# Masked cross-attention block followed by a top-2 mixture-of-experts feed-forward

A Trainium2 kernel in raw Bass, and a series of changes to it. Each change is traced through the code, then its result is given.

The kernel runs two phases, each engine following its own instruction stream. In `batches`, the tensor engine forms attention scores, probabilities times values and numbered projection jobs, while the scalar engine applies Exp and copies, and the vector engine takes maxima, normalises and computes the top-2 gates. The sync queue moves Q, K and outputs through DRAM, and the gpsimd queue scatters routing records into `table`. In `tiles`, 71 expert tiles pass through a four-slot ring: gather records and tokens, transpose, two matmuls around Gelu, then an accumulating scatter into `out`. Counting semaphores order the engines and the DMAs, and explicit drains order dependent instructions on the vector engine.

## The inputs

The reference program's inputs, by name, type and shape:

~~~text
x: float32 [8, 512, 256]
ctx_1024: float32 [8, 512, 256]
mask_Bx1x1xS2_bf1: bool [8, 1, 1, 512]
L0_xattn_Wq: float32 [256, 256]
L0_xattn_Wk: float32 [256, 256]
L0_xattn_Wv: float32 [256, 256]
L0_xattn_Wo: float32 [256, 256]
L0_ffn_Wg: float32 [256, 8]
L0_ffn_W1: float32 [8, 256, 1024]
L0_ffn_b1: float32 [8, 1024]
L0_ffn_W2: float32 [8, 1024, 256]
L0_ffn_b2: float32 [8, 256]
~~~

## The kernel

This version passes the check below. Parts that the changes do not touch are left out, as marked.

~~~python
from contextlib import ExitStack
import concourse.bass as bass
from concourse import mybir
F32 = mybir.dt.float32
F32R = mybir.dt.float32r
I32 = mybir.dt.int32
U32 = mybir.dt.uint32
U8 = mybir.dt.uint8
ALU = mybir.AluOpType
ACT = mybir.ActivationFunctionType
AX = mybir.AxisListType.X
P = 128
NB, T, D = 8, 512, 256
NH, DH = 16, 16
G = 4
NG = NH // G
QT = T // P
KD = D // P
E, FF = 8, 1024
KF = FF // P
CAP = 2 * 2 * NB * T // E
REGION = NB * T
NREG = 2 * E
NTOK = NB * T
TILES = (2 * NTOK - E) // P + E
LEAD = 6
STEPS = NG * QT
SCALE = DH ** -0.5
EPS = 1e-5
BIG = 3e38
RING = 4
SROWS, TROWS = 96, 98
JOBS = {0: ["T0n", "T1n"], 1: ["V1"], 2: ["R1"], 3: ["Q0n"], 4: ["K0n"], 5: ["K1n"], 6: ["R2"], 7: ["Q1n"],
        8: ["O0p"], 9: ["O1p"], 10: ["R3"], 11: ["V0n"], 12: ["U0p", "U1p"], 13: ["Lp"], 14: ["R0n"],
        15: ["Pp"]}
AHEAD = ["T0n", "T1n", "Q0n", "K0n", "K1n", "Q1n", "V0n", "R0n"]
NORM_STEPS = [4, 5, 6, 10]
FIRST, MID, LAST, TAIL = range(4)
def jobs_of(kind):
    if kind == TAIL:
        return ["O0p", "O1p", "U0p", "U1p", "Lp", "Pp"]
    return [n for j in sorted(JOBS) for n in JOBS[j]
            if not (kind == FIRST and n[-1] == "p") and not (kind == LAST and n[-1] == "n")]
PER = len(jobs_of(MID))
def number(b, kind, name):
    before = len(AHEAD) + (0 if kind == FIRST else len(jobs_of(FIRST)) - PER)
    if kind == TAIL:
        return before + (NB - 1) * PER + len(jobs_of(LAST)) + jobs_of(kind).index(name)
    return before + b * PER + jobs_of(kind).index(name)
def build(nc, x, ctxT, mask, WqT, WkT, WvT, WoT, Wg, W1, b1, W2, b2, out):
    with ExitStack() as ctx:
        def sem(name):
            return ctx.enter_context(nc.semaphore(name))
        place = [nc.sbuf_base + (-nc.sbuf_base) % 64]
        ctx.enter_context(nc.sbuf_tensor("arena", [P, (nc.sbuf_usable_end - place[0]) // 4 - 16], F32))
        def at(name, shape, dt=F32):
            n = 1 if dt == U8 else 4
            for s in shape[1:]:
                n *= s
            t = nc.alloc_sbuf_tensor_at(name, shape, dt, offset=place[0])
            place[0] += n + (-n) % 32
            return t
        b1r = at("b1r", [P, E, FF])
# ... lines 64 to 70 left out
        mhalf = at("mhalf", [P, QT])
        expert_i = at("expert_i", [P, TILES], I32)
        rows_i = at("rows_i", [P, TILES + RING], I32)
        pick = at("pick", [P, TILES, 2])
        base = at("base", [P, 2, E])
        tio = at("tio", [P, TILES])
        pio = at("pio", [P, 1])
        eio = at("eio", [P, E])
        ex = at("ex", [P, 10, E])
        nint = at("nint", [P, E], I32)
        shared = place[0]
        X = at("X", [P, RING, D])
        meta_in = at("meta_in", [P, RING, 4])
        rowidx = at("rowidx", [P, RING], I32)
        XT = at("XT", [P, KD, P])
        hb = at("hb", [P, FF])
# ... lines 87 to 91 left out
        wcol = at("wcol", [P, 2])
        ffn_end = place[0]
        place[0] = shared
        wo_sb = at("wo_sb", [P, KD, D])
        big = nc.alloc_sbuf_tensor_at("big", [P, 2, TILES, E], F32, offset=place[0])
        tab = nc.alloc_sbuf_tensor_at("tab", [P, 10, TILES], F32, offset=place[0] + 4 * 2 * TILES * E)
        oN = at("oN", [P, 2, T])
        oT = at("oT", [P, 2, T])
        rb = at("rb", [P, 2, T])
        mask_f = nc.alloc_sbuf_tensor_at("mask_f", [NB, T], F32, offset=place[0])
        mask_u8 = nc.alloc_sbuf_tensor_at("mask_u8", [NB, T], U8, offset=place[0] + 4 * T)
        xR = at("xR", [P, QT, D])
        x1 = at("x1", [P, QT, D])
# ... lines 105 to 118 left out
        basis = at("basis", [P, 2, QT, E])
        place[0] = max(place[0], ffn_end)
        upto = place[0]
        W1s = at("W1s", [P, E, KD, FF])
        W2s = at("W2s", [P, E, KF, D])
        weights_end = place[0]
        place[0] = upto
        Qs = at("Qs", [TROWS, NG, G, T])
        Ks = at("Ks", [TROWS, NG, G, T])
        probs = at("probs", [P, 2, G, T])
        V = at("V", [P, QT, NH, 2 * DH])
# ... lines 130 to 133 left out
        xnT = at("xnT", [P, KD, T])
        cT = at("cT", [P, KD, T])
        Qhi = at("Qhi", [P, 2, T])
        Qlo = at("Qlo", [P, 2, T])
        Khi = at("Khi", [P, 2, T])
        Klo = at("Klo", [P, 2, T])
        oraw = at("oraw", [P, 2, T])
        negmax = at("negmax", [P, 2, G * QT])
        mhi = at("mhi", [G * QT, 2, P])
        mlo = at("mlo", [G * QT, 2, P])
        ast = at("ast", [P, QT, 6])
        mv1 = at("mv1", [P, QT, 2])
        r1 = at("r1", [P, QT])
        attention_end = place[0]
        fill0 = nc.alloc_sbuf_tensor_at("fill0", [P, NREG * REGION // P, 4], F32, offset=upto)
        assert max(weights_end, attention_end) <= nc.sbuf_usable_end - 64
        psMax = ctx.enter_context(nc.psum_tensor("psMax", [P, 2, 512], F32))
        psT = ctx.enter_context(nc.psum_tensor("psT", [P, 4, 512], F32))
        psO = ctx.enter_context(nc.psum_tensor("psO", [P, 512], F32))
        psM = ctx.enter_context(nc.psum_tensor("psM", [P, 512], F32))
        qd = nc.dram_tensor("qd", [3 * DH, NH, T], F32, kind="Internal").ap()
        kd = nc.dram_tensor("kd", [NB, 2 * DH + 1, NH, T], F32, kind="Internal").ap()
        od = nc.dram_tensor("od", [NH, 2 * DH, T], F32, kind="Internal").ap()
        rdend = nc.dram_tensor("rdend", [NH, T], F32, kind="Internal").ap()
        table = nc.dram_tensor("table", [NREG * REGION + P, 4], F32, kind="Internal").ap()
        h2d = nc.dram_tensor("h2d", [NTOK + P, D], F32, kind="Internal").ap()
        pool_step = sem("pool_step")
        sp_step = sem("sp_step")
        wload = sem("wload")
        bload = sem("bload")
        setup = sem("setup")
        vset = sem("vset")
        maskst = sem("maskst")
        xa_in = sem("xa_in")
        ct_in = sem("ct_in")
        xr_in = sem("xr_in")
        ln1_stat = sem("ln1_stat")
        ln1_rs = sem("ln1_rs")
        ln1 = sem("ln1")
        job_mm = sem("job_mm")
        job_rd = sem("job_rd")
        hi_done = sem("hi_done")
        filled = [sem(f"filled{g}") for g in range(NG)]
# ... lines 177 to 200 left out
        empty_st = sem("empty_st")
        scat = sem("scat")
        tiles_done = sem("tiles_done")
        w_in = sem("w_in")
        tio_done = sem("tio_done")
        rix = sem("rix")
        g_meta = [sem(f"g_meta{i}") for i in range(RING)]
        g_x = [sem(f"g_x{i}") for i in range(RING)]
        x_tr = sem("x_tr")
        x_trc = sem("x_trc")
        h_mm = sem("h_mm")
        h_b = sem("h_b")
        h_g = sem("h_g")
        h_tr = sem("h_tr")
        h_trc = sem("h_trc")
        h_trd = sem("h_trd")
        y_mm = sem("y_mm")
        y_done = sem("y_done")
        added = sem("added")
        def wait(eng, s, value):
            if not isinstance(value, int) or value > 0:
                eng.wait_ge(s, value)
        def batches(eng, body):
            body(0, FIRST)
            with eng.Fori(1, NB - 1) as b:
                body(b, MID)
            body(NB - 1, LAST)
        def tiles(eng, body):
            rounds = (TILES - 3) // RING
            body(0, 0, 0)
            with eng.Fori(0, rounds) as i:
                for u in range(1, RING + 1):
                    body(i * RING + u, u % RING, i + u // RING)
            for t in range(rounds * RING + 1, TILES):
                body(t, t % RING, t // RING)
        FILLS = 16 * 4
        STORES = 16 * 5
        ROWS4 = (lambda b: x[b].rearrange("(t p) d -> p t d", p=P))
        block = ctx.enter_context(nc.Block())
        @block.sync
        def _(sp):
            def store_parts(b, half):
                hs = slice(half * 8, half * 8 + 8)
                def put(dst, r, part):
                    sp.dma_start(dst[r:r + DH, hs, :].rearrange("d h n -> h d n"),
                                 part[:, half, :]).then_inc(stored[half], 16)
                put(qd, 0, Qhi)
                put(qd, DH, Qlo)
                put(qd, 2 * DH, Qhi)
                put(kd[b], 0, Khi)
                put(kd[b], DH, Klo)
            def fill(b, g):
                sp.sem_inc(sp_step, 1)
                sp.wait_ge(stored[g // 2], STORES * (b + 1))
                hs = slice(g * G, g * G + G)
                for r, src in ((0, qd[0:32, hs, :]), (32, qd[16:48, hs, :])):
                    sp.dma_start(Qs[r:r + 32, g, :, :], src).then_inc(filled[g], 16)
                for r, n in ((0, 32), (32, 33)):
                    sp.dma_start(Ks[r:r + n, g, :, :], kd[b][0:n, hs, :]).then_inc(filled[g], 16)
            def store_out(g):
                sp.dma_start(od[g * G:g * G + G, :, :].rearrange("h r n -> (h r) n"),
                             oraw[:, g % 2, :]).then_inc(o_out[g % 2], 16)
            def put_max(g):
                i = g % 2
                sp.dma_start(Qs[96:97, g, :, :], mhi[:, i, :]).then_inc(mrow[g], 16)
                sp.dma_start(Qs[97:98, g, :, :], mlo[:, i, :]).then_inc(mrow[g], 16)
            def out_load(n):
                sp.wait_ge(o_out[0], 32 * n)
                sp.wait_ge(o_out[1], 32 * n)
                sp.dma_start(den[:, :], od[:, DH, :].rearrange("h (a n) -> h a n", n=NH * T // P)).then_inc(den_in, 16)
                wait(sp, o_norm, 2 * (n - 1))
                for half in range(2):
                    sp.dma_start(oT[:, half, :], od[half * 8:half * 8 + 8, 0:DH, :]).then_inc(ot_in, 16)
            def den_back(n):
                sp.wait_ge(den_rd, n)
                sp.dma_start(rdend.rearrange("h (a n) -> h a n", n=NH * T // P), rden[:, :]).then_inc(den_st, 16)
                sp.wait_ge(den_st, 16 * n)
                for half in range(2):
                    sp.dma_start(rb[:, half, :], rdend[half * 8:half * 8 + 8].unsqueeze(1).to_broadcast(
                        [8, DH, T])).then_inc(rb_in, 16)
# ... lines 281 to 298 left out
            def body(b, kind):
                num = lambda name: number(b, kind, name)
                if kind != LAST:
                    sp.wait_ge(job_rd, num("T1n") + 1)
                    sp.dma_start(xA[:, :, :], ROWS4((b + 2) % NB)).then_inc(xa_in, 16)
                if kind != FIRST:
                    sp.wait_ge(st_mm, 32 * b)
                    fill(b, 3)
                    sp.wait_ge(o_copy, 4 * b)
                    store_out(3)
                if kind != LAST:
                    sp.wait_ge(job_rd, num("V1") + 1)
                    sp.dma_start(cT[:, :, :], ctxT[b + 1].rearrange("(k p) n -> p k n", p=P)).then_inc(ct_in, 16)
                if kind != FIRST:
                    out_load(b)
                sp.wait_ge(job_rd, num("R1") + 1)
                put_max(1)
                if kind != FIRST:
                    wait(sp, x1_done, 2 * (b - 1))
                    sp.dma_start(xR[:, :, :], ROWS4(b - 1)).then_inc(xr_in, 16)
                    den_back(b)
                    sp.wait_ge(ot_in, 32 * b)
                    sp.sem_inc(sp_step, 1)
                sp.wait_ge(o_copy, 4 * b + 1)
                store_out(0)
                if kind != LAST:
                    sp.wait_ge(job_rd, num("K0n") + 1)
                    sp.sem_inc(sp_step, 1)
                    sp.wait_ge(filled[1], FILLS * (b + 1))
                    store_parts(b + 1, 0)
                sp.wait_ge(job_rd, num("R2") + 1)
                put_max(2)
                if kind != LAST:
                    sp.wait_ge(st_mm, 32 * b + 8)
                    fill(b + 1, 0)
                    sp.wait_ge(job_rd, num("Q1n") + 1)
                    sp.wait_ge(filled[3], FILLS * (b + 1))
                    store_parts(b + 1, 1)
                    sp.wait_ge(st_mm, 32 * b + 16)
                    fill(b + 1, 1)
                sp.wait_ge(o_copy, 4 * b + 2)
                store_out(1)
                sp.wait_ge(job_rd, num("R3") + 1)
                put_max(3)
                if kind != LAST:
                    sp.wait_ge(st_mm, 32 * b + 24)
                    fill(b + 1, 2)
                sp.wait_ge(o_copy, 4 * b + 3)
                store_out(2)
                if kind != LAST:
                    sp.wait_ge(job_rd, num("R0n") + 1)
                    put_max(0)
            batches(sp, body)
            sp.wait_ge(o_copy, 4 * NB)
            store_out(3)
# ... lines 354 to 362 left out
        def _(pe):
            def scores_max(b, h, qt):
                g, hh = h // G, h % G
                if qt == 0 and hh == 0:
                    pe.wait_ge(filled[g], FILLS * (b + 1))
                wait(pe, max_rd, 4 * (NH * b + h) + qt - 1)
                nc.tensor.matmul(psMax[:, qt % 2, :], Qs[0:SROWS, g, hh, qt * P:(qt + 1) * P].bitcast(F32R),
                                 Ks[0:SROWS, g, hh, :].bitcast(F32R), start=True, stop=True).then_inc(smax_mm, 1)
            def scores_t(b, j, pair):
                g, kt = j // QT, j % QT
                if kt == 0 and pair == 0:
                    pe.wait_ge(mrow[g], 32 * (b + 1))
                wait(pe, exp_rd, 32 * b + 2 * j + pair - 1)
                for hh in (2 * pair, 2 * pair + 1):
                    last = nc.tensor.matmul(psT[:, hh, :], Ks[0:TROWS, g, hh, kt * P:(kt + 1) * P].bitcast(F32R),
                                            Qs[0:TROWS, g, hh, :].bitcast(F32R), start=True, stop=True)
                last.then_inc(st_mm, 1)
            def values(b, j):
                g, kt = j // QT, j % QT
                pe.wait_ge(exp_rd, 2 * (STEPS * b + j) + 2)
                if kt == 0:
                    wait(pe, o_copy, NG * b + g)
                for hh in range(G):
                    last = nc.tensor.matmul(psO[32 * hh:32 * hh + 32, :], V[:, kt, g * G + hh, :],
                                            probs[:, j % 2, hh, :], start=(kt == 0), stop=(kt == QT - 1))
                last.then_inc(pv_mm, 1)
            def job(b, kind, name, n=None):
                n = number(b, kind, name) if n is None else n
                wait(pe, job_rd, n)
                what = name[0]
                if what == "T":
# ... lines 394 to 398 left out
                elif what in "QK":
                    half = int(name[1])
                    w, src = (wq_sb, xnT) if what == "Q" else (wk_sb, cT)
                    if name[:2] == "K0":
                        pe.wait_ge(ct_in, 16 * (b + 2))
# ... lines 404 to 413 left out
                elif what == "R":
                    g = int(name[1])
                    nb = b + 1 if name[-1] == "n" else b
                    pe.wait_ge(max_rd, 4 * (NH * nb + G * g + G))
                    last = nc.tensor.transpose(psM[0:G * QT, 0:P], negmax[:, g % 2, :], ident[:, :])
# ... lines 419 to 449 left out
            for h in range(LEAD):
                for qt in range(QT):
                    scores_max(0, h, qt)
                if h == G - 1:
                    job(-1, FIRST, "R0n", len(AHEAD) - 1)
            def body(b, kind):
                names = jobs_of(kind)
                for j in range(STEPS):
                    h = j + LEAD
                    ahead = h < NH or kind != LAST
                    hb_ = b + h // NH
                    if ahead:
                        scores_max(hb_, h % NH, 0)
                    scores_t(b, j, 0)
                    if ahead:
                        scores_max(hb_, h % NH, 1)
                    scores_t(b, j, 1)
                    if ahead:
                        scores_max(hb_, h % NH, 2)
                    for name in JOBS.get(j, []):
                        if name in names:
                            job(b, kind, name)
                    if ahead:
                        scores_max(hb_, h % NH, 3)
                    if j > 0:
                        values(b, j - 1)
                    elif kind != FIRST:
                        values(b - 1, STEPS - 1)
# ... lines 478 to 481 left out
            def expert_of(t):
                return pe.value_load(expert_i[0:1, bass.ds(t, 1)], min_val=0, max_val=E - 1)
            def transpose_tokens(t, u, r):
                pe.wait_ge(g_x[u], 16 * (r + 1))
                wait(pe, x_trc, t)
                for k in range(KD):
                    last = nc.tensor.transpose(psM[:, k * P:(k + 1) * P], X[:, u, k * P:(k + 1) * P], ident[:, :])
                last.then_inc(x_tr, 1)
            def first_product(t, half, e):
                pe.wait_ge(x_trc, t + 1)
                wait(pe, h_b, 2 * t - 1 + half)
                for k in range(KD):
                    last = nc.tensor.matmul(psT[:, half, :], XT[:, k, :],
                                            W1s[:, bass.ds(e, 1), k, half * 512:(half + 1) * 512],
                                            start=(k == 0), stop=(k == KD - 1))
                last.then_inc(h_mm, 1)
            def transpose_hidden(t):
                for half, copied in enumerate((h_trc, h_trd)):
                    pe.wait_ge(h_g, 2 * t + half + 1)
                    wait(pe, copied, t)
                    for k in range(4):
                        c = 4 * half + k
                        last = nc.tensor.transpose(psT[:, 2 + half, k * P:(k + 1) * P], hg[:, c * P:(c + 1) * P],
                                                   ident[:, :])
                    last.then_inc(h_tr, 1)
            def second_product(t, u, e):
                wait(pe, y_done, t - 1)
                for half, copied in enumerate((h_trc, h_trd)):
                    pe.wait_ge(copied, t + 1)
                    for k in range(4):
                        c = 4 * half + k
                        last = nc.tensor.matmul(psMax[:, u % 2, 0:D], hT[:, c, :], W2s[:, bass.ds(e, 1), c, :],
                                                start=(c == 0), stop=(c == KF - 1))
                last.then_inc(y_mm, 1)
# ... lines 516 to 522 left out
            def expert_step(t, u, r):
                more = not isinstance(t, int) or t + 1 < TILES
                if more:
                    e1 = expert_of(t + 1)
                    first_product(t + 1, 0, e1)
                transpose_hidden(t)
                if more:
                    first_product(t + 1, 1, e1)
                if not isinstance(t, int) or t + 2 < TILES:
                    transpose_tokens(t + 2, (u + 2) % RING, r + (u + 2) // RING)
                second_product(t, u, expert_of(t))
            tiles(pe, expert_step)
        @block.scalar
        def _(act):
            def exp_step(b, j):
                n = STEPS * b + j
                for pair in range(2):
                    act.wait_ge(st_mm, 2 * n + pair + 1)
                    if pair == 0:
                        wait(act, pv_mm, n - 1)
                    nc.scalar.activation(probs[:, j % 2, 2 * pair:2 * pair + 2, :], psT[:, 2 * pair:2 * pair + 2, :],
                                         ACT.Exp, scale=SCALE).then_inc(exp_rd, 1)
            def out_copy(b, g):
                n = NG * b + g
                act.wait_ge(pv_mm, QT * n + QT)
                if not isinstance(b, int) or n >= 2:
                    k = b * 2 + g // 2
                    act.wait_ge(o_out[g % 2], 16 * k)
                nc.scalar.copy(oraw[:, g % 2, :], psO[:, :]).then_inc(o_copy, 1)
            def job(b, kind, name, n=None):
# ... lines 553 to 565 left out
                else:
                    wait(act, stored[i], STORES * (b + 1))
                    dst = Qhi if what == "Q" else Khi
                    nc.scalar.copy(dst[:, i, :].bitcast(F32R), psM[:, :]).then_inc(hi_done, 1)
# ... lines 570 to 572 left out
            for n, name in enumerate(AHEAD[:-1]):
                job(-1, FIRST, name, n)
            def body(b, kind):
                names = jobs_of(kind)
                for j in range(STEPS):
                    exp_step(b, j)
                    for name in JOBS.get(j, []):
                        if name in names:
                            job(b, kind, name)
                            if name == "Lp":
                                gate(b)
                    if j % QT == 0:
                        if j > 0:
                            out_copy(b, j // QT - 1)
                        elif kind != FIRST:
                            out_copy(b - 1, NG - 1)
            def gate(n):
                act.wait_ge(shifted, n)
                nc.scalar.activation(small[:, 2, :], small[:, 1, :], ACT.Exp).then_inc(gate_exp, 1)
            batches(act, body)
            out_copy(NB - 1, NG - 1)
            for name in jobs_of(TAIL):
# ... lines 595 to 597 left out
            def tokens_copy(t):
                act.wait_ge(x_tr, t + 1)
                wait(act, h_mm, 2 * t)
                nc.scalar.copy(XT[:, :, :], psM[:, 0:D].rearrange("p (k n) -> p k n", k=KD)).then_inc(x_trc, 1)
            def expert_step(t, u, r):
                for half in range(2):
                    act.wait_ge(h_b, 2 * t + half + 1)
                    wait(act, h_tr, 2 * t - 1 + half)
                    nc.scalar.activation(hg[:, half * 512:(half + 1) * 512], hb[:, half * 512:(half + 1) * 512],
                                         ACT.Gelu).then_inc(h_g, 1)
                act.wait_ge(h_tr, 2 * t + 1)
                wait(act, y_mm, t)
                nc.scalar.copy(hT[:, 0:4, :], psT[:, 2, :].rearrange("p (k n) -> p k n", k=4)).then_inc(h_trc, 1)
                if not isinstance(t, int) or t + 2 < TILES:
                    tokens_copy(t + 2)
            tokens_copy(0)
# ... lines 614 to 616 left out
        def _(dve):
            v = nc.vector
            def statistics(src, st, mv, i):
                v.bn_stats(st[:, i, :], src[:, i, :])
                dve.drain()
                return v.bn_aggr(mv[:, i, :], st[:, i, :])
            def finish_statistics(mv, done):
                dve.drain()
                v.tensor_scalar(mv[:, :, 1:2], mv[:, :, 1:2], EPS, None, ALU.add).then_inc(done, 1)
            def normalise(dst, src, mv, rs, i):
                return v.tensor_scalar(dst[:, i, :], src[:, i, :], mv[:, i, 0:1], rs[:, i:i + 1],
                                       ALU.subtract, ALU.mult)
            def take_max(b, h, qt):
                g, hh = h // G, h % G
                dve.wait_ge(smax_mm, 4 * (NH * b + h) + qt + 1)
                v.tensor_reduce(negmax[:, g % 2, hh * QT + qt:hh * QT + qt + 1], psMax[:, qt % 2, :], AX, ALU.max,
                                negate=True).then_inc(max_rd, 1)
            def job(b, kind, name, n=None):
                n = number(b, kind, name) if n is None else n
                what = name[0]
                if what in "TUV":
                    return
                dve.wait_ge(job_mm, n + 1)
                i = int(name[1]) if what not in "LP" else 0
                if what in "QK":
                    before = 0 if isinstance(b, int) and b < 0 else 4 * (b + 1)
                    mine = {"Q0": 1, "K0": 2, "K1": 3, "Q1": 4}[name[:2]]
                    dve.wait_ge(hi_done, before + mine)
                    hi, lo = (Qhi, Qlo) if what == "Q" else (Khi, Klo)
                    v.tensor_tensor(lo[:, i, :].bitcast(F32R), psM[:, :], hi[:, i, :], ALU.subtract).then_inc(job_rd, 1)
                elif what == "R":
                    nb = b + 1 if name[-1] == "n" else b
                    wait(dve, mrow[(i + 2) % NG], 32 * (nb + i // 2))
                    v.tensor_copy(mhi[:, i % 2, :].bitcast(F32R), psM[0:G * QT, 0:P])
                    dve.drain()
                    v.tensor_tensor(mlo[:, i % 2, :].bitcast(F32R), psM[0:G * QT, 0:P], mhi[:, i % 2, :],
                                    ALU.subtract).then_inc(job_rd, 1)
                elif what == "O":
                    if i == 0:
                        dve.wait_ge(xr_in, 16 * b)
                        wait(dve, x1_st, 32 * (b - 1))
                    v.tensor_tensor(x1[:, 2 * i:2 * i + 2, :], psM[:, :].rearrange("p (t d) -> p t d", t=2),
                                    xR[:, 2 * i:2 * i + 2, :], ALU.add).then_inc(x1_done, 1)
# ... lines 660 to 664 left out
                elif what == "L":
                    v.tensor_copy(small[:, 0, :], psM[:, 0:QT * E]).then_inc(job_rd, 1)
                else:
                    v.tensor_copy(prefix[:, :, :, :, :], psM[:, 0:4 * QT * E].rearrange(
                        "p (a k t e) -> p a k t e", a=2, k=2, t=QT)).then_inc(job_rd, 1)
            def sm(i):
                return small[:, i, :].rearrange("p (t e) -> p t e", e=E)
            def wide(i):
                return col[:, i, :].unsqueeze(2).to_broadcast([P, QT, E])
            def one_hot(best, src, dst, t0):
                v.tensor_tensor(sm(t0), src, wide(best), ALU.is_equal)
                dve.drain()
                v.tensor_tensor(sm(t0), sm(t0), rev[:, :, :], ALU.mult)
                dve.drain()
                v.tensor_reduce(col[:, 11, :], sm(t0), AX, ALU.max)
                dve.drain()
                v.tensor_tensor(dst, sm(t0), wide(11), ALU.is_equal)
            def gates(n):
                dve.drain()
                wait(dve, scat, 16 * 2 * QT * (n - 1))
                v.tensor_reduce(col[:, 0, :], sm(0), AX, ALU.max)
                dve.drain()
                v.tensor_tensor(sm(1), sm(0), wide(0), ALU.subtract).then_inc(shifted, 1)
                dve.wait_ge(gate_exp, n)
                v.tensor_reduce(col[:, 1, :], sm(2), AX, ALU.add)
                dve.drain()
                v.reciprocal(col[:, 2, :], col[:, 1, :])
                dve.drain()
                v.tensor_tensor(sm(3), sm(2), wide(2), ALU.mult)
                dve.drain()
                v.tensor_reduce(col[:, 3, :], sm(3), AX, ALU.max)
                dve.drain()
                one_hot(3, sm(3), choice[:, 0, :, :], 4)
                dve.drain()
                v.scalar_tensor_tensor(out=sm(5), in0=choice[:, 0, :, :], scalar=-BIG, in1=sm(0),
                                       op0=ALU.mult, op1=ALU.add)
                dve.drain()
                v.tensor_reduce(col[:, 4, :], sm(5), AX, ALU.max)
                dve.drain()
                one_hot(4, sm(5), choice[:, 1, :, :], 6)
                dve.drain()
                v.tensor_tensor(sm(7), sm(3), choice[:, 1, :, :], ALU.mult).then_inc(choice_done, 1)
                dve.drain()
                v.tensor_reduce(col[:, 5, :], sm(7), AX, ALU.add)
                dve.drain()
                v.tensor_tensor(col[:, 6, :], col[:, 3, :], col[:, 5, :], ALU.add)
                dve.drain()
                v.tensor_scalar(col[:, 6, :], col[:, 6, :], 1e-9, None, ALU.add)
                dve.drain()
                v.reciprocal(col[:, 7, :], col[:, 6, :])
                dve.drain()
                v.tensor_tensor(meta[:, :, 0], col[:, 3, :], col[:, 7, :], ALU.mult)
                v.tensor_tensor(meta[:, :, 1], col[:, 5, :], col[:, 7, :], ALU.mult)
                v.tensor_copy(meta[:, :, 2].bitcast(I32), idf[:, :])
                dve.drain()
                v.tensor_scalar(idf[:, :], idf[:, :], float(T), None, ALU.add)
# ... lines 721 to 734 left out
            def norm_denominators(n):
                dve.wait_ge(den_in, 16 * n)
                v.reciprocal(rden[:, :], den[:, :]).then_inc(den_rd, 1)
            def norm_outputs(n):
                dve.wait_ge(rb_in, 32 * n)
                dve.wait_ge(ot_in, 32 * n)
                for half in range(2):
                    v.tensor_tensor(oN[:, half, :], oT[:, half, :], rb[:, half, :], ALU.mult).then_inc(o_norm, 1)
# ... lines 743 to 768 left out
            def second_norm(n):
                dve.wait_ge(ln2_rs, n)
                for i in range(QT):
                    last = normalise(h2, x1, mv2, r2, i)
                last.then_inc(ln2, 1)
# ... lines 774 to 782 left out
            for j in range(4):
                first_norm(2, j)
            def body(b, kind):
                names = jobs_of(kind)
                for j in range(STEPS):
                    h = j + LEAD
                    ahead = h < NH or kind != LAST
                    for qt in range(QT):
                        if qt == 3:
                            for name in JOBS.get(j, []):
                                if name in names:
                                    job(b, kind, name)
                        if ahead:
                            take_max(b + h // NH, h % NH, qt)
                    if kind != LAST and j in NORM_STEPS:
                        first_norm(b + 3, NORM_STEPS.index(j))
                    if kind != FIRST:
                        if j == 3:
                            norm_denominators(b)
                        elif j == 7:
                            norm_outputs(b)
                        elif j == 11:
                            second_norm(b)
                        elif j == 13:
                            gates(b)
                        elif j == 15:
                            routes(b)
            batches(dve, body)
            norm_denominators(NB)
            norm_outputs(NB)
# ... lines 813 to 819 left out
            def e_(i):
                return ex[:, i, :].unsqueeze(1).to_broadcast([P, TILES, E])
            dve.wait_ge(pv_mm, 16 * NB)
            dve.drain()
# ... lines 824 to 843 left out
            dve.drain()
            wide_t = tio[:, :].unsqueeze(2).to_broadcast([P, TILES, E])
            v.tensor_tensor(big[:, 0, :, :], wide_t, e_(8), ALU.is_ge)
            v.tensor_tensor(big[:, 1, :, :], wide_t, e_(7), ALU.is_ge)
            dve.drain()
            v.tensor_tensor(big[:, 0, :, :], big[:, 0, :, :], big[:, 1, :, :], ALU.subtract)
            dve.drain()
            for i, src in enumerate((e_(8), e_(2), e_(4), eio[:, :].unsqueeze(1).to_broadcast([P, TILES, E]))):
                v.tensor_tensor(big[:, 1, :, :], big[:, 0, :, :], src, ALU.mult)
                dve.drain()
# ... lines 854 to 879 left out
            dve.drain()
            v.tensor_scalar(rows_i[:, 0:TILES], tab[:, 4, :], float(NREG * REGION), None, ALU.add)
            v.memset(rows_i[:, TILES:TILES + RING], NREG * REGION)
            dve.drain()
            v.tensor_copy(ex[:, 9, :], ex[:, 0, :]).then_inc(tiles_done, 1)
            def bias(t, half, e):
                dve.wait_ge(h_mm, 2 * t + half + 1)
                wait(dve, h_g, 2 * t - 1 + half)
                v.tensor_tensor(hb[:, half * 512:(half + 1) * 512], psT[:, half, :],
                                b1r[:, bass.ds(e, 1), half * 512:(half + 1) * 512], ALU.add).then_inc(h_b, 1)
            def expert_of(t):
                return dve.value_load(expert_i[0:1, bass.ds(t, 1)], min_val=0, max_val=E - 1)
            def expert_step(t, u, r):
                more = not isinstance(t, int) or t + 1 < TILES
                dve.wait_ge(g_meta[u], 16 * (r + 1))
                v.tensor_tensor(wpair[:, u % 2, :], meta_in[:, u, 0:2], pick[:, bass.ds(t, 1), :], ALU.mult)
                if more:
                    e1 = expert_of(t + 1)
                    bias(t + 1, 0, e1)
                dve.drain()
                v.tensor_reduce(wcol[:, u % 2:u % 2 + 1], wpair[:, u % 2, :], AX, ALU.add)
                dve.wait_ge(h_tr, 2 * t + 2)
                wait(dve, y_mm, t)
                v.tensor_copy(hT[:, 4:8, :], psT[:, 3, :].rearrange("p (k n) -> p k n", k=4)).then_inc(h_trd, 1)
                if more:
                    bias(t + 1, 1, e1)
                e = expert_of(t)
                dve.wait_ge(y_mm, t + 1)
                v.tensor_tensor(y0[:, :], psMax[:, u % 2, 0:D], b2r[:, bass.ds(e, 1), :], ALU.add)
                dve.drain()
                wait(dve, added, 16 * (t - 1))
                v.tensor_scalar(y[:, u % 2, :], y0[:, :], wcol[:, u % 2:u % 2 + 1], None, ALU.mult).then_inc(y_done, 1)
            dve.wait_ge(tiles_done, 1)
            dve.wait_ge(bload, 32)
            e0 = expert_of(0)
            bias(0, 0, e0)
            bias(0, 1, e0)
            tiles(dve, expert_step)
        @block.gpsimd
        def _(pool):
            g = nc.gpsimd
            g.memset(fill0[:, :, :], 0.0)
            g.memset(rb[:, :, :], 0.0).then_inc(tio_done, 1)
            pool.wait_ge(tio_done, 1)
            g.memset(fill0[:, :, 2:3].bitcast(I32), NTOK).then_inc(tio_done, 1)
            pool.wait_ge(tio_done, 2)
            pool.dma_start(table[0:NREG * REGION].rearrange("(p r) c -> p r c", p=P), fill0[:, :, :]).then_inc(empty_st, 16)
            pool.dma_start(table[NREG * REGION:], fill0[:, 0, :]).then_inc(empty_st, 16)
            pool.dma_start(h2d[NTOK:], rb[:, 0, 0:D]).then_inc(empty_st, 16)
            g.memset(ident[:, :], 0.0)
            g.memset(upper[:, :], 1.0)
# ... lines 931 to 936 left out
            g.iota(count[:, :, :], [[REGION, 2], [2 * REGION, E]], base=0, channel_multiplier=0,
                   allow_small_or_imprecise_dtypes=True)
            g.iota(tio[:, :], [[1, TILES]], base=0, channel_multiplier=0, allow_small_or_imprecise_dtypes=True)
            g.iota(eio[:, :], [[1, E]], base=0, channel_multiplier=0, allow_small_or_imprecise_dtypes=True)
            g.iota(pio[:, :], [[0, 1]], base=0, channel_multiplier=1,
                   allow_small_or_imprecise_dtypes=True).then_inc(tio_done, 1)
            pool.wait_ge(tio_done, 3)
            g.affine_select(out=ident[:, :], in_=ident[:, :], compare_op=ALU.not_equal, fill=1.0, base=0,
                            pattern=[[-1, P]], channel_multiplier=1)
            g.affine_select(out=upper[:, :], in_=upper[:, :], compare_op=ALU.is_gt, fill=0.0, base=0,
                            pattern=[[1, P]], channel_multiplier=-1).then_inc(setup, 1)
            def inverse_root(mv, rs, stat, done, n):
                pool.wait_ge(stat, n)
                g.tensor_tensor(rs[:, :], mv[:, :, 1], mhalf[:, :], ALU.pow).then_inc(done, 1)
            def keep(n):
                pool.wait_ge(ln2, n)
                pool.dma_start(out[n - 1].rearrange("(t p) d -> p t d", p=P), x1[:, :, :]).then_inc(x1_st, 16)
                pool.dma_start(h2d[0:NTOK].rearrange("(b t p) d -> b p t d", b=NB, p=P)[n - 1], h2[:, :, :]).then_inc(x1_st, 16)
            def scatter(n):
                pool.wait_ge(route, n)
                pool.sem_inc(pool_step, 1)
                for k in range(2):
                    for t in range(QT):
                        g.indirect_dma_start(table[:, :], bass.IndirectOffsetOnAxis(
                            ap=ridx[:, k, t:t + 1].bitcast(U32), axis=0), meta[:, t, :], None).then_inc(scat, 16)
            inverse_root(mv1, r1, ln1_stat, ln1_rs, 1)
            inverse_root(mv1, r1, ln1_stat, ln1_rs, 2)
            pool.wait_ge(empty_st, 48)
            def body(b, kind):
                if kind != LAST:
                    inverse_root(mv1, r1, ln1_stat, ln1_rs, b + 3)
                if kind != FIRST:
                    inverse_root(mv2, r2, ln2_stat, ln2_rs, b)
                    keep(b)
                    scatter(b)
            batches(pool, body)
            inverse_root(mv2, r2, ln2_stat, ln2_rs, NB)
            keep(NB)
            scatter(NB)
            def gather_meta(t, u):
                g.tensor_copy(rowidx[:, u:u + 1], rows_i[:, bass.ds(t, 1)]).then_inc(rix, 1)
                pool.wait_ge(rix, t + 1)
                pool.sem_inc(pool_step, 1)
                g.indirect_dma_start(meta_in[:, u, :], None, table[:, :], bass.IndirectOffsetOnAxis(
                    ap=rowidx[:, u:u + 1].bitcast(U32), axis=0)).then_inc(g_meta[u], 16)
            def gather_tokens(t, u, r):
                pool.wait_ge(g_meta[u], 16 * (r + 1))
                wait(pool, x_tr, t - RING + 1)
                pool.sem_inc(pool_step, 1)
                g.indirect_dma_start(X[:, u, :], None, h2d[:, :], bass.IndirectOffsetOnAxis(
                    ap=meta_in[:, u, 2:3].bitcast(U32), axis=0)).then_inc(g_x[u], 16)
            pool.wait_ge(tiles_done, 1)
            pool.wait_ge(scat, 16 * 2 * QT * NB)
            pool.wait_ge(x1_st, 32 * NB)
            for t in range(RING):
                gather_meta(t, t)
            for t in range(RING - 1):
                gather_tokens(t, t, 0)
            out_rows = out.rearrange("b t d -> (b t) d")
            def expert_step(t, u, r):
                if not isinstance(t, int) or t + 3 < TILES:
                    gather_tokens(t + 3, (u + 3) % RING, r + (u + 3) // RING)
                pool.wait_ge(y_done, t + 1)
                pool.sem_inc(pool_step, 1)
                g.indirect_dma_start(out_rows, bass.IndirectOffsetOnAxis(ap=meta_in[:, u, 2:3].bitcast(U32), axis=0),
                                     y[:, u % 2, :], None, compute_op=ALU.add, bounds_check=NTOK - 1,
                                     oob_is_err=False).then_inc(added, 16)
                pool.wait_ge(added, 16 * (t + 1))
                if not isinstance(t, int) or t + RING < TILES:
                    gather_meta(t + RING, u)
            tiles(pool, expert_step)
def kernel(x, ctx_1024, mask_Bx1x1xS2_bf1, L0_xattn_Wq, L0_xattn_Wk, L0_xattn_Wv, L0_xattn_Wo,
           L0_ffn_Wg, L0_ffn_W1, L0_ffn_b1, L0_ffn_W2, L0_ffn_b2):
    import numpy as np
    import concourse.bacc as bacc
    from concourse.bass_utils import run_bass_kernel_spmd
    arrays = {
        "x": np.asarray(x),
        "ctxT": np.ascontiguousarray(np.asarray(ctx_1024).transpose(0, 2, 1)),
# ... lines 1016 to 1025 left out
    args = [nc.dram_tensor(n, a.shape, mybir.dt.from_np(a.dtype), kind="ExternalInput").ap()
            for n, a in arrays.items()]
    out = nc.dram_tensor("out", (NB, T, D), F32, kind="ExternalOutput").ap()
# ... lines 1029 to 1032 left out
~~~

## The check

Each version is built for the chip and then run in the instruction-level simulator with its race detector on. The run must end, and the outputs must be finite and agree with the reference within bounds. A version can fail by a data race (a PSUM bank conflict among them), a semaphore race, a deadlock, NaN or inf, wrong values, a read of memory that it has not written, or a refusal by the build. The simulator fills memory that was never written with NaN and refuses most reads of bytes that still belong to an earlier tile.

## Change 1, to the kernel above

~~~diff
--- before.py
+++ after.py
@@ -896,7 +896,8 @@
                 if more:
                     e1 = expert_of(t + 1)
                     bias(t + 1, 0, e1)
-                dve.drain()
+                else:
+                    dve.drain()
                 v.tensor_reduce(wcol[:, u % 2:u % 2 + 1], wpair[:, u % 2, :], AX, ALU.add)
                 dve.wait_ge(h_tr, 2 * t + 2)
                 wait(dve, y_mm, t)
@@ -906,8 +907,8 @@
                 e = expert_of(t)
                 dve.wait_ge(y_mm, t + 1)
                 v.tensor_tensor(y0[:, :], psMax[:, u % 2, 0:D], b2r[:, bass.ds(e, 1), :], ALU.add)
-                dve.drain()
                 wait(dve, added, 16 * (t - 1))
+                dve.drain()
                 v.tensor_scalar(y[:, u % 2, :], y0[:, :], wcol[:, u % 2:u % 2 + 1], None, ALU.mult).then_inc(y_done, 1)
             dve.wait_ge(tiles_done, 1)
             dve.wait_ge(bload, 32)
~~~

In the vector engine's `expert_step`, the drain ahead of the `wcol` reduction moves into an `else` branch, and the drain after the `y0` addition now follows the `added` wait. Two things are to be checked: whether `tensor_reduce` sees the finished `wpair` when only `bias` stands between them, and whether the final `tensor_scalar` sees finished `y0` and `wcol` before it writes `y`.

With `TILES` = 71, tiles 0 to 69 have `more` true and skip the first drain; only tile 70 takes the `else`. On tile t the write of `wpair[:, u % 2, :]` has no `then_inc`, and `bias(t + 1, 0, e1)` waits for `h_mm` ≥ 2t + 3 and `h_g` ≥ 2t + 1. The Gelu giving that `h_g` and the `first_product` giving that `h_mm` each wait for `h_b` ≥ 2t + 1, the increment of half 0 of tile t. That addition was issued before the `wpair` write, so neither wait covers the write, and `tensor_reduce` reads `wpair` unordered against it.

The Trainium skill's page "VectorE: DVE Perf Modes" found no stale read once one DVE op intervened, as the addition in `bias` does here, so by that measurement the chip would not be harmed; the simulator's ordering rule is still broken.

Behind the `added` wait a drain finishes `y0` and `wcol` before `tensor_scalar`. `added` ≥ 16(t − 1) covers scatters 0 to t − 2, which frees `y[:, u % 2, :]`. This second place holds; the race on `wpair` remains.

Verdict: it fails with a data race.

Result: the version failed with a data race.

~~~text
RaceCondition: Single-core race (core 0)
READ(wpair_76) without proper synchronization with prior op WRITE(wpair_76) which is DVE instruction #1207, but this READ is only synchronized with DVE instructions through #1205.
Prior Instruction I-4965 : DVE TensorTensor wait:S[g_meta0]>=16 out=[dt.float32@wpair_76_set:[[4, 128], [1, 2]]] in=[dt.float32@meta_in_68_set:[[16, 128], [1, 2]], dt.float32@pick_60_set:[[142, 128], [1, 2]]] op=AluOpType.mult 
Current Instruction I-4984 : DVE TensorReduce out=[dt.float32@wcol_77_set:[[2, 128], [1, 1]]] in=[dt.float32@wpair_76_set:[[4, 128], [1, 2]]] op=AluOpType.add axis=AxisListType.X 
~~~

## Change 2, to the kernel above

~~~diff
--- before.py
+++ after.py
@@ -226,12 +226,13 @@
                 body(b, MID)
             body(NB - 1, LAST)
         def tiles(eng, body):
-            rounds = (TILES - 3) // RING
+            rounds = (TILES - 4) // RING
             body(0, 0, 0)
+            body(1, 1, 0)
             with eng.Fori(0, rounds) as i:
-                for u in range(1, RING + 1):
+                for u in range(2, RING + 2):
                     body(i * RING + u, u % RING, i + u // RING)
-            for t in range(rounds * RING + 1, TILES):
+            for t in range(rounds * RING + 2, TILES):
                 body(t, t % RING, t // RING)
         FILLS = 16 * 4
         STORES = 16 * 5
~~~

The change peels a second tile off the front of `tiles`, shifts the loop's offsets by one, and recomputes `rounds` and the start of the tail. Two things are to be checked: whether every tile below `TILES` runs once with `u` and `r` matching its ring slot and round, and whether `gather_tokens` and `gather_meta` still issue every transfer that later `g_x` and `g_meta` waits count.

`TILES` is (8192 − 8) // 128 + 8 = 71, so `rounds` is 67 // 4 = 16. `body(0, 0, 0)` and `body(1, 1, 0)` take tiles 0 and 1. The loop has i from 0 to 15 and u from 2 to 5, so i × 4 + u covers 2 to 65. The tail covers 66 to 70. That is 2 + 64 + 5 = 71 tiles, each once. For t = 4i + u, t % 4 equals `u % RING` and t // 4 equals `i + u // RING`, so slot and round match, u = 4 and 5 included.

`gather_meta` is primed for tiles 0 to 3, and steps 0 to 66 issue tiles 4 to 70. `gather_tokens` is primed for 0 to 2, and steps 0 to 67 issue 3 to 70. Loop steps skip the bound test, but at t = 65 they reach 68 and 69, both below 71. Tile 70 sits in slot 2 at round 17; its waits ask for 16 × 18, and slot 2 receives 18 transfers (2, 6, …, 70) on each semaphore. Every counted transfer is issued.

Verdict: it passes the check.

Result: the version passed the check.

## Change 3, to the kernel above

~~~diff
--- before.py
+++ after.py
@@ -222,7 +222,8 @@
                 eng.wait_ge(s, value)
         def batches(eng, body):
             body(0, FIRST)
-            with eng.Fori(1, NB - 1) as b:
+            body(1, MID)
+            with eng.Fori(2, NB - 1) as b:
                 body(b, MID)
             body(NB - 1, LAST)
         def tiles(eng, body):
~~~

The change takes batch 1 out of the `Fori` loop in `batches` and issues it as a separate `MID` body with an integer `b`. Two things are to be checked: whether waits that `wait` drops at `b = 1`, such as those on `o_norm`, `x1_done` and `scat`, are ones needing no earlier increment, and whether `number` and the `isinstance` tests give that body the loop's counts.

With `NB` = 8 the batches are 0, then 1, then 2 to 6 in the loop, then 7, each once. At b = 1 `wait` receives `2 * (n - 1)` for `o_norm`, `2 * (b - 1)` for `x1_done` and `16 * 2 * QT * (n - 1)` for `scat`, all 0, and drops them; inside the loop a wait for 0 is met at once. `norm_outputs(1)` and `scatter(1)` are the first calls of their kind, because `FIRST` skips both, and the `FIRST` job list has no `O0p` or `O1p` to read `xR`. No earlier increment is needed.

`number` uses `kind`, `name` and arithmetic on b alone. `PER` is 18, `FIRST` has 12 jobs and `AHEAD` 8, so `FIRST` numbers 8 to 19 and batch 1 starts at 8 + 12 − 18 + 18 = 20. In `out_copy`, n = 4b + g is at least 3, with b − 1 = 0 and g = 3 for the first call, so the `o_out` wait stays. In the Q and K jobs b < 0 is false, so `before` is 4(1 + 1) = 8. These are the loop's counts.

Verdict: it passes the check.

Result: the version passed the check.
